# CIN tower kernel: split-residual subtraction moved from VectorE to GpSimd, with the layer activations re-placed between SBUF and PSUM

A Trainium2 kernel in raw Bass, reviewed for correctness before it was run.

## The reference

~~~python
import numpy as np
import jax
import jax.numpy as jnp
def _softmax(x, axis=-1):
    return jax.nn.softmax(x, axis=axis)
def _gelu(x):
    return jax.nn.gelu(x, approximate=True)
def _silu(x):
    return jax.nn.silu(x)
def _sigmoid(x):
    return jax.nn.sigmoid(x)
def _layernorm(x, axis=-1, eps=1e-05):
    m = jnp.mean(x, axis=axis, keepdims=True)
    v = jnp.var(x, axis=axis, keepdims=True)
    return (x - m) / jnp.sqrt(v + eps)
def _scatter_add(tgt, idx, src, axis=0):
    return tgt.at[idx].add(src)
def _segment_sum(src, seg, n):
    return jax.ops.segment_sum(src, seg, n)
kernel_name = 'mk_dlrm_tower_d1_rec_r8_524a89'
def setup_inputs(seed: int=0):
    np.random.seed(seed)
    _w = jnp.asarray
    def _rec_inputs():
        import jax
        import jax.numpy as jnp
        _tk = jax.random.key(seed)
        dense_ctx = jax.random.normal(jax.random.fold_in(_tk, 190), (512, 16), jnp.float32)
        ids = jnp.stack([jax.random.randint(jax.random.fold_in(_tk, 200 + f), (512,), 0, v, jnp.int32) for f, v in enumerate([1250, 1250, 125000, 1250, 1250, 125000, 125000, 12500, 125000, 1000, 1000, 125000, 1000, 1250, 1000, 12500, 1250, 125000, 1000, 12500, 12500, 12500, 1000, 12500, 12500, 1000, 12500, 1000, 125000, 1000, 1000, 1250, 1000, 1250, 12500, 1250, 1250, 1000, 12500])], axis=1)
        tbl_0 = 0.05 * jax.random.normal(jax.random.fold_in(_tk, 500 + 0), (1250, 16), jnp.float32)
        tbl_1 = 0.05 * jax.random.normal(jax.random.fold_in(_tk, 500 + 1), (1250, 16), jnp.float32)
        tbl_2 = 0.05 * jax.random.normal(jax.random.fold_in(_tk, 500 + 2), (125000, 16), jnp.float32)
        tbl_3 = 0.05 * jax.random.normal(jax.random.fold_in(_tk, 500 + 3), (1250, 16), jnp.float32)
        tbl_4 = 0.05 * jax.random.normal(jax.random.fold_in(_tk, 500 + 4), (1250, 16), jnp.float32)
        tbl_5 = 0.05 * jax.random.normal(jax.random.fold_in(_tk, 500 + 5), (125000, 16), jnp.float32)
        tbl_6 = 0.05 * jax.random.normal(jax.random.fold_in(_tk, 500 + 6), (125000, 16), jnp.float32)
        tbl_7 = 0.05 * jax.random.normal(jax.random.fold_in(_tk, 500 + 7), (12500, 16), jnp.float32)
        tbl_8 = 0.05 * jax.random.normal(jax.random.fold_in(_tk, 500 + 8), (125000, 16), jnp.float32)
        tbl_9 = 0.05 * jax.random.normal(jax.random.fold_in(_tk, 500 + 9), (1000, 16), jnp.float32)
        tbl_10 = 0.05 * jax.random.normal(jax.random.fold_in(_tk, 500 + 10), (1000, 16), jnp.float32)
        tbl_11 = 0.05 * jax.random.normal(jax.random.fold_in(_tk, 500 + 11), (125000, 16), jnp.float32)
        tbl_12 = 0.05 * jax.random.normal(jax.random.fold_in(_tk, 500 + 12), (1000, 16), jnp.float32)
        tbl_13 = 0.05 * jax.random.normal(jax.random.fold_in(_tk, 500 + 13), (1250, 16), jnp.float32)
        tbl_14 = 0.05 * jax.random.normal(jax.random.fold_in(_tk, 500 + 14), (1000, 16), jnp.float32)
        tbl_15 = 0.05 * jax.random.normal(jax.random.fold_in(_tk, 500 + 15), (12500, 16), jnp.float32)
        tbl_16 = 0.05 * jax.random.normal(jax.random.fold_in(_tk, 500 + 16), (1250, 16), jnp.float32)
        tbl_17 = 0.05 * jax.random.normal(jax.random.fold_in(_tk, 500 + 17), (125000, 16), jnp.float32)
        tbl_18 = 0.05 * jax.random.normal(jax.random.fold_in(_tk, 500 + 18), (1000, 16), jnp.float32)
        tbl_19 = 0.05 * jax.random.normal(jax.random.fold_in(_tk, 500 + 19), (12500, 16), jnp.float32)
        tbl_20 = 0.05 * jax.random.normal(jax.random.fold_in(_tk, 500 + 20), (12500, 16), jnp.float32)
        tbl_21 = 0.05 * jax.random.normal(jax.random.fold_in(_tk, 500 + 21), (12500, 16), jnp.float32)
        tbl_22 = 0.05 * jax.random.normal(jax.random.fold_in(_tk, 500 + 22), (1000, 16), jnp.float32)
        tbl_23 = 0.05 * jax.random.normal(jax.random.fold_in(_tk, 500 + 23), (12500, 16), jnp.float32)
        tbl_24 = 0.05 * jax.random.normal(jax.random.fold_in(_tk, 500 + 24), (12500, 16), jnp.float32)
        tbl_25 = 0.05 * jax.random.normal(jax.random.fold_in(_tk, 500 + 25), (1000, 16), jnp.float32)
        tbl_26 = 0.05 * jax.random.normal(jax.random.fold_in(_tk, 500 + 26), (12500, 16), jnp.float32)
        tbl_27 = 0.05 * jax.random.normal(jax.random.fold_in(_tk, 500 + 27), (1000, 16), jnp.float32)
        tbl_28 = 0.05 * jax.random.normal(jax.random.fold_in(_tk, 500 + 28), (125000, 16), jnp.float32)
        tbl_29 = 0.05 * jax.random.normal(jax.random.fold_in(_tk, 500 + 29), (1000, 16), jnp.float32)
        tbl_30 = 0.05 * jax.random.normal(jax.random.fold_in(_tk, 500 + 30), (1000, 16), jnp.float32)
        tbl_31 = 0.05 * jax.random.normal(jax.random.fold_in(_tk, 500 + 31), (1250, 16), jnp.float32)
        tbl_32 = 0.05 * jax.random.normal(jax.random.fold_in(_tk, 500 + 32), (1000, 16), jnp.float32)
        tbl_33 = 0.05 * jax.random.normal(jax.random.fold_in(_tk, 500 + 33), (1250, 16), jnp.float32)
        tbl_34 = 0.05 * jax.random.normal(jax.random.fold_in(_tk, 500 + 34), (12500, 16), jnp.float32)
        tbl_35 = 0.05 * jax.random.normal(jax.random.fold_in(_tk, 500 + 35), (1250, 16), jnp.float32)
        tbl_36 = 0.05 * jax.random.normal(jax.random.fold_in(_tk, 500 + 36), (1250, 16), jnp.float32)
        tbl_37 = 0.05 * jax.random.normal(jax.random.fold_in(_tk, 500 + 37), (1000, 16), jnp.float32)
        tbl_38 = 0.05 * jax.random.normal(jax.random.fold_in(_tk, 500 + 38), (12500, 16), jnp.float32)
        _rk = jax.random.fold_in(_tk, 7)
        W_top1 = 0.05 * jax.random.normal(jax.random.fold_in(_tk, 801), (400, 512), jnp.float32)
        W_top2 = 0.0441942 * jax.random.normal(jax.random.fold_in(_tk, 802), (512, 256), jnp.float32)
        W_top3 = 0.0625 * jax.random.normal(jax.random.fold_in(_tk, 803), (256, 1), jnp.float32)
        b_top1 = jnp.zeros((512,), jnp.float32)
        b_top2 = jnp.zeros((256,), jnp.float32)
        return (dense_ctx, ids, tbl_0, tbl_1, tbl_2, tbl_3, tbl_4, tbl_5, tbl_6, tbl_7, tbl_8, tbl_9, tbl_10, tbl_11, tbl_12, tbl_13, tbl_14, tbl_15, tbl_16, tbl_17, tbl_18, tbl_19, tbl_20, tbl_21, tbl_22, tbl_23, tbl_24, tbl_25, tbl_26, tbl_27, tbl_28, tbl_29, tbl_30, tbl_31, tbl_32, tbl_33, tbl_34, tbl_35, tbl_36, tbl_37, tbl_38, W_top1, b_top1, W_top2, b_top2, W_top3)
    dense_ctx, ids, tbl_0, tbl_1, tbl_2, tbl_3, tbl_4, tbl_5, tbl_6, tbl_7, tbl_8, tbl_9, tbl_10, tbl_11, tbl_12, tbl_13, tbl_14, tbl_15, tbl_16, tbl_17, tbl_18, tbl_19, tbl_20, tbl_21, tbl_22, tbl_23, tbl_24, tbl_25, tbl_26, tbl_27, tbl_28, tbl_29, tbl_30, tbl_31, tbl_32, tbl_33, tbl_34, tbl_35, tbl_36, tbl_37, tbl_38, W_top1, b_top1, W_top2, b_top2, W_top3 = _rec_inputs()
    def _L0_rec_setup():
        import jax, jax.numpy as jnp
        import numpy as np
        M_FIELDS = 39
        EMB_D = 16
        UNITS = [128, 128, 128]
        BATCH = 256
        def _cin_forward(x, ws, bs):
            b, m, D = x.shape
            prev = x
            logit = []
            for k in range(len(ws)):
                h = prev.shape[1]
                z = jnp.einsum('bmd,bhd->bdmh', x, prev).reshape(b, D, m * h)
                t = jnp.einsum('bdc,co->bdo', z, ws[k]) + bs[k]
                t = jnp.transpose(t, (0, 2, 1))
                norm = jnp.sqrt(jnp.sum(t * t, axis=(-2, -1), keepdims=True))
                t = t / norm
                logit.append(t)
                prev = t
            return jnp.sum(jnp.concatenate(logit, axis=1), axis=-1)
        key = jax.random.key(seed)
        ks = jax.random.split(key, 4)
        x = jax.random.normal(ks[0], (BATCH, M_FIELDS, EMB_D), dtype=jnp.float32)
        w0 = jax.random.normal(ks[1], (M_FIELDS * M_FIELDS, UNITS[0]), dtype=jnp.float32) * 0.05
        w1 = jax.random.normal(ks[2], (UNITS[0] * M_FIELDS, UNITS[1]), dtype=jnp.float32) * 0.05
        w2 = jax.random.normal(ks[3], (UNITS[1] * M_FIELDS, UNITS[2]), dtype=jnp.float32) * 0.05
        b0 = jnp.zeros((UNITS[0],), dtype=jnp.float32)
        b1 = jnp.zeros((UNITS[1],), dtype=jnp.float32)
        b2 = jnp.zeros((UNITS[2],), dtype=jnp.float32)
        return {'x': x, 'w0': w0, 'w1': w1, 'w2': w2, 'b0': b0, 'b1': b1, 'b2': b2}
    _L0_rec_all = _L0_rec_setup()
    _L0_rec_in = {k: v for k, v in _L0_rec_all.items() if k in ('w0', 'w1', 'w2', 'b0', 'b1', 'b2')}
    del _L0_rec_all
    return {'dense_ctx': dense_ctx, 'ids': ids, 'tbl_0': tbl_0, 'tbl_1': tbl_1, 'tbl_2': tbl_2, 'tbl_3': tbl_3, 'tbl_4': tbl_4, 'tbl_5': tbl_5, 'tbl_6': tbl_6, 'tbl_7': tbl_7, 'tbl_8': tbl_8, 'tbl_9': tbl_9, 'tbl_10': tbl_10, 'tbl_11': tbl_11, 'tbl_12': tbl_12, 'tbl_13': tbl_13, 'tbl_14': tbl_14, 'tbl_15': tbl_15, 'tbl_16': tbl_16, 'tbl_17': tbl_17, 'tbl_18': tbl_18, 'tbl_19': tbl_19, 'tbl_20': tbl_20, 'tbl_21': tbl_21, 'tbl_22': tbl_22, 'tbl_23': tbl_23, 'tbl_24': tbl_24, 'tbl_25': tbl_25, 'tbl_26': tbl_26, 'tbl_27': tbl_27, 'tbl_28': tbl_28, 'tbl_29': tbl_29, 'tbl_30': tbl_30, 'tbl_31': tbl_31, 'tbl_32': tbl_32, 'tbl_33': tbl_33, 'tbl_34': tbl_34, 'tbl_35': tbl_35, 'tbl_36': tbl_36, 'tbl_37': tbl_37, 'tbl_38': tbl_38, 'W_top1': W_top1, 'b_top1': b_top1, 'W_top2': W_top2, 'b_top2': b_top2, 'W_top3': W_top3, 'L0_rec_w0': _L0_rec_in['w0'], 'L0_rec_w1': _L0_rec_in['w1'], 'L0_rec_w2': _L0_rec_in['w2'], 'L0_rec_b0': _L0_rec_in['b0'], 'L0_rec_b1': _L0_rec_in['b1'], 'L0_rec_b2': _L0_rec_in['b2']}
def reference(dense_ctx, ids, tbl_0, tbl_1, tbl_2, tbl_3, tbl_4, tbl_5, tbl_6, tbl_7, tbl_8, tbl_9, tbl_10, tbl_11, tbl_12, tbl_13, tbl_14, tbl_15, tbl_16, tbl_17, tbl_18, tbl_19, tbl_20, tbl_21, tbl_22, tbl_23, tbl_24, tbl_25, tbl_26, tbl_27, tbl_28, tbl_29, tbl_30, tbl_31, tbl_32, tbl_33, tbl_34, tbl_35, tbl_36, tbl_37, tbl_38, W_top1, b_top1, W_top2, b_top2, W_top3, L0_rec_w0, L0_rec_w1, L0_rec_w2, L0_rec_b0, L0_rec_b1, L0_rec_b2):
    import jax
    import jax.numpy as jnp
    def _L0_rec_ref(x, w0, w1, w2, b0, b1, b2):
        import jax, jax.numpy as jnp
        import numpy as np
        M_FIELDS = 39
        EMB_D = 16
        UNITS = [128, 128, 128]
        BATCH = 256
        def _cin_forward(x, ws, bs):
            b, m, D = x.shape
            prev = x
            logit = []
            for k in range(len(ws)):
                h = prev.shape[1]
                z = jnp.einsum('bmd,bhd->bdmh', x, prev).reshape(b, D, m * h)
                t = jnp.einsum('bdc,co->bdo', z, ws[k]) + bs[k]
                t = jnp.transpose(t, (0, 2, 1))
                norm = jnp.sqrt(jnp.sum(t * t, axis=(-2, -1), keepdims=True))
                t = t / norm
                logit.append(t)
                prev = t
            return jnp.sum(jnp.concatenate(logit, axis=1), axis=-1)
        return _cin_forward(x, [w0, w1, w2], [b0, b1, b2])
    e = jnp.stack([tbl_0[ids[:, 0]], tbl_1[ids[:, 1]], tbl_2[ids[:, 2]], tbl_3[ids[:, 3]], tbl_4[ids[:, 4]], tbl_5[ids[:, 5]], tbl_6[ids[:, 6]], tbl_7[ids[:, 7]], tbl_8[ids[:, 8]], tbl_9[ids[:, 9]], tbl_10[ids[:, 10]], tbl_11[ids[:, 11]], tbl_12[ids[:, 12]], tbl_13[ids[:, 13]], tbl_14[ids[:, 14]], tbl_15[ids[:, 15]], tbl_16[ids[:, 16]], tbl_17[ids[:, 17]], tbl_18[ids[:, 18]], tbl_19[ids[:, 19]], tbl_20[ids[:, 20]], tbl_21[ids[:, 21]], tbl_22[ids[:, 22]], tbl_23[ids[:, 23]], tbl_24[ids[:, 24]], tbl_25[ids[:, 25]], tbl_26[ids[:, 26]], tbl_27[ids[:, 27]], tbl_28[ids[:, 28]], tbl_29[ids[:, 29]], tbl_30[ids[:, 30]], tbl_31[ids[:, 31]], tbl_32[ids[:, 32]], tbl_33[ids[:, 33]], tbl_34[ids[:, 34]], tbl_35[ids[:, 35]], tbl_36[ids[:, 36]], tbl_37[ids[:, 37]], tbl_38[ids[:, 38]]], axis=1)
    z = _L0_rec_ref(e, L0_rec_w0, L0_rec_w1, L0_rec_w2, L0_rec_b0, L0_rec_b1, L0_rec_b2)
    z = z.reshape(z.shape[0], -1)
    h = jnp.concatenate([z, dense_ctx], axis=1)
    h = jnp.maximum(h @ W_top1 + b_top1, 0.0)
    h = jnp.maximum(h @ W_top2 + b_top2, 0.0)
    y = h @ W_top3
    return y
_drawn_inputs = setup_inputs
def setup_inputs(seed=0):
    import zlib
    import numpy as np
    out = dict(_drawn_inputs(seed))
    spreads = {'b_top1': (0.0, 0.1),
     'b_top2': (0.0, 0.1),
     'L0_rec_b0': (0.0, 0.1),
     'L0_rec_b1': (0.0, 0.1),
     'L0_rec_b2': (0.0, 0.1)}
    factors = {'tbl_0': 8.0,
     'tbl_1': 8.0,
     'tbl_2': 8.0,
     'tbl_3': 8.0,
     'tbl_4': 8.0,
     'tbl_5': 8.0,
     'tbl_6': 8.0,
     'tbl_7': 8.0,
     'tbl_8': 8.0,
     'tbl_9': 8.0,
     'tbl_10': 8.0,
     'tbl_11': 8.0,
     'tbl_12': 8.0,
     'tbl_13': 8.0,
     'tbl_14': 8.0,
     'tbl_15': 8.0,
     'tbl_16': 8.0,
     'tbl_17': 8.0,
     'tbl_18': 8.0,
     'tbl_19': 8.0,
     'tbl_20': 8.0,
     'tbl_21': 8.0,
     'tbl_22': 8.0,
     'tbl_23': 8.0,
     'tbl_24': 8.0,
     'tbl_25': 8.0,
     'tbl_26': 8.0,
     'tbl_27': 8.0,
     'tbl_28': 8.0,
     'tbl_29': 8.0,
     'tbl_30': 8.0,
     'tbl_31': 8.0,
     'tbl_32': 8.0,
     'tbl_33': 8.0,
     'tbl_34': 8.0,
     'tbl_35': 8.0,
     'tbl_36': 8.0,
     'tbl_37': 8.0,
     'tbl_38': 8.0,
     'L0_rec_w0': 5.954,
     'L0_rec_w1': 8.0,
     'L0_rec_w2': 8.0}
    for name, (base, spread) in spreads.items():
        noise = np.random.default_rng([zlib.crc32(name.encode()), seed]).standard_normal(out[name].shape)
        drawn = base * np.exp(spread * noise) if base else spread * noise
        out[name] = jnp.asarray(drawn.astype(out[name].dtype))
    for name, factor in factors.items():
        out[name] = (out[name] * factor).astype(out[name].dtype)
    return out
~~~

## The kernel before

This version passed the check below.

~~~python
import concourse.bass as bass
import numpy as np
from concourse import mybir
from contextlib import ExitStack
FIELDS = 39
EMB = 16
BATCH = 512
UNITS = 128
TOP1, TOP2 = 512, 256
CB = 32
CHUNKS = BATCH // CB
ROWS = CB * EMB
GATHERS = 10
SLOT_FIELDS = 128 // CB
LAST_SLOTS = FIELDS * CB - (GATHERS - 1) * 128
OFFSETS = (FIELDS + 1) // 2
PER_TILE = 128 // FIELDS
PAIR_TILES = -(-OFFSETS // PER_TILE)
PAIR_ROWS = PER_TILE * FIELDS
LAST_PAIR_ROWS = (OFFSETS - PER_TILE * (PAIR_TILES - 1)) * FIELDS
PAIR_OFFSETS = list(range(1, OFFSETS)) + [0]
GROUP = 3
CIN_GROUPS = [list(range(g, g + GROUP)) for g in range(0, FIELDS, GROUP)]
PAIR_GROUPS = [[0, 1], [2, 3], [4, 5], [6]]
NG, NP = len(CIN_GROUPS), len(PAIR_GROUPS)
PER_BODY = NG + NP + NG
RING = 5
SPLIT = 12
SPLIT_SLOTS = 3
SPLIT_GROUPS = [(1, i) for i in range(SPLIT)] + [(2, i) for i in range(SPLIT)]
PAIRED = (GROUP - 1) * NG
assert len(SPLIT_GROUPS) % SPLIT_SLOTS == 0
assert PER_BODY % RING == 0 and FIELDS % GROUP == 0
SCRATCH_FIELDS = FIELDS + 5 * SLOT_FIELDS
def cin_kernel(nc, idx_in, base_in, table, ctx_t, w0a, w0b, w1, w2, b0, b1, b2,
               w_top1, b_top1, w_top2, b_top2, w_top3, out):
    f32, f32r, i32 = mybir.dt.float32, mybir.dt.float32r, mybir.dt.int32
    ALU, ACT, AX = mybir.AluOpType, mybir.ActivationFunctionType, mybir.AxisListType
    F32_MAX = float(np.finfo(np.float32).max)
    scratch = nc.dram_tensor("x_scratch", [CHUNKS, SCRATCH_FIELDS * CB, EMB], f32, kind="Internal").ap()
    with ExitStack() as ctx:
        def sb(name, shape, dt=f32):
            return ctx.enter_context(nc.sbuf_tensor(name, shape, dt))
        def pb(name):
            return ctx.enter_context(nc.psum_tensor(name, [128, 512], f32))
        def sem(name):
            return ctx.enter_context(nc.semaphore(name))
        ids_sb = sb("ids_sb", [128, CHUNKS * GATHERS], i32)
        base_sb = sb("base_sb", [128, GATHERS], i32)
        idx = sb("idx", [128, 2, GATHERS], i32)
        gathered = sb("gathered", [128, 2, GATHERS, EMB])
        x_rep = sb("x_rep", [128, ROWS])
        x_rot = sb("x_rot", [128, PAIR_TILES, ROWS])
        x_all = sb("x_all", [128, FIELDS, ROWS])
        z = sb("z", [128, RING, GROUP, ROWS])
        ht = sb("ht", [128, 6, ROWS])
        h0 = ht[:, 0:3, :].rearrange("p k n -> p (k n)")
        t = [ht[:, 5 - k, :] for k in range(3)]
        ssq = sb("ssq", [128, 3, CB])
        dsum = sb("dsum", [128, 3, CB])
        root = sb("root", [128, 3, CB])
        r = sb("r", [128, 3, CB])
        ra = sb("ra", [128, 3, CB])
        rb = sb("rb", [128, 3, CB])
        rc = sb("rc", [128, 3, CB])
        ones = sb("ones", [128, 128])
        w0_sb = sb("w0_sb", [128, PAIR_TILES, UNITS])
        w_sb = {k: sb(f"w{k}_sb", [128, PAIRED + NG - SPLIT, UNITS]) for k in (1, 2)}
        w_hi = {k: sb(f"w{k}_hi", [128, SPLIT, UNITS], f32r) for k in (1, 2)}
        w_lo = {k: sb(f"w{k}_lo", [128, SPLIT, UNITS], f32r) for k in (1, 2)}
        z_hi = sb("z_hi", [128, SPLIT_SLOTS, ROWS], f32r)
        z_lo = sb("z_lo", [128, SPLIT_SLOTS, ROWS], f32r)
        bias = sb("bias", [128, 3])
        top3_sb = sb("top3_sb", [128, TOP2 // 128])
        btop1_sb = sb("btop1_sb", [128, TOP1 // 128])
        btop2_sb = sb("btop2_sb", [128, TOP2 // 128])
        z_tiles = z[:, :, :, :].rearrange("p s j n -> p (s j) n")
        w0b_sb = z_tiles[:, RING * GROUP - 2:RING * GROUP, :].rearrange("p a (b o) -> p (a b) o", o=UNITS)
        w_raw = {1: z_tiles[:, RING * GROUP - 5:RING * GROUP - 2, :],
                 2: ht[:, 2:5, :]}
        w_raw = {k: v.rearrange("p a (b o) -> p (a b) o", o=UNITS)[:, 0:SPLIT, :] for k, v in w_raw.items()}
        h1 = x_all[:, 0:TOP1 // 128, :]
        h2 = x_all[:, TOP1 // 128:TOP1 // 128 + TOP2 // 128, :]
        y_sb = x_all[0:1, 6, :]
        top1_sb = x_all[:, 7:10, :]
        top1c_sb = x_all[0:EMB, 10, :]
        ctx_sb = x_all[0:EMB, 11, :]
        top2_sb = x_all[:, 12:14, :].rearrange("p a (b n) -> p (a b) n", n=TOP2)
        acc = [pb("acc0"), pb("acc1"), pb("acc2")]
        norm2 = pb("norm2")
        top_ps = [pb(f"top{n}") for n in range(TOP1 // 128)]
        u = [top_ps[0], top_ps[1], norm2]
        ids_loaded = sem("ids_loaded")
        idx_made = sem("idx_made")
        gather_done = sem("gather_done")
        scratch_written = sem("scratch_written")
        pairs_loaded = sem("pairs_loaded")
        fields_loaded = [sem(f"fields_loaded{g}") for g in range(NG)]
        w0_loaded = sem("w0_loaded")
        w0_folded = sem("w0_folded")
        bias_loaded = sem("bias_loaded")
        w_loaded = {1: sem("w1_loaded"), 2: sem("w2_loaded")}
        top_loaded = sem("top_loaded")
        top_bias_loaded = sem("top_bias_loaded")
        w_hi_made = sem("w_hi_made")
        w_lo_made = sem("w_lo_made")
        hi_ready = sem("hi_ready")
        lo_ready = sem("lo_ready")
        ones_made = sem("ones_made")
        z_ready = sem("z_ready")
        z_used = sem("z_used")
        scaled = [None, sem("scaled1"), sem("scaled2")]
        biased = [sem(f"biased{k}") for k in range(3)]
        squared = [sem(f"squared{k}") for k in range(3)]
        summed = [sem(f"summed{k}") for k in range(3)]
        norm_done = sem("norm_done")
        root_done = sem("root_done")
        r_step = sem("r_step")
        h_ready = sem("h_ready")
        h1_ps = sem("h1_ps")
        h1_done = sem("h1_done")
        h2_ps = sem("h2_ps")
        h2_done = sem("h2_done")
        y_ps = sem("y_ps")
        y_done = sem("y_done")
        y_stored = sem("y_stored")
        PARTS = [slice(0, BATCH - CB), slice(BATCH - CB, BATCH)]
        PAIR_LOADS = 2 * PER_TILE + 1
        R_STEPS = 4
        def group_no(body, i):
            return body * PER_BODY + (NP + i)
        def groups_through(k, chunk):
            if k == 1:
                return group_no(chunk, NG)
            if k == 0:
                return NP if isinstance(chunk, int) and chunk == 0 else group_no(chunk - 1, NG + NP)
            return group_no(chunk, PER_BODY) - (NP if isinstance(chunk, int) and chunk == CHUNKS - 1 else 0)
        def has_split(k, tiles):
            return k > 0 and tiles[0] // GROUP < SPLIT
        def split_no(c, k, i):
            return c * len(SPLIT_GROUPS) + (k - 1) * SPLIT + i
        def split_slot_free(c, k, i):
            before = (k - 1) * SPLIT + i - SPLIT_SLOTS
            if before < 0:
                if isinstance(c, int) and c == 0:
                    return None
                c = c - 1
            k, i = SPLIT_GROUPS[before]
            if k == 1:
                return group_no(c, i + 1)
            return group_no(c, NG + NP + i + 1) - (NP if isinstance(c, int) and c == CHUNKS - 1 else 0)
        def group_at(c, k, i):
            return i if k == 1 else NG + i + (0 if isinstance(c, int) and c == CHUNKS - 1 else NP)
        def over_bodies(eng, body):
            body(0, True, False)
            with eng.Fori(1, CHUNKS - 1) as c:
                body(c, False, False)
            body(CHUNKS - 1, False, True)
        block = ctx.enter_context(nc.Block())
        @block.gpsimd
        def _(pool):
            nc.gpsimd.memset(ones[:, :], 1.0).then_inc(ones_made, 1)
            def make_rows(c, parity):
                nc.gpsimd.tensor_tensor(out=idx[:, parity, :], in0=ids_sb[:, bass.ds(c * GATHERS, GATHERS)],
                                        in1=base_sb[:, :], op=ALU.add).then_inc(idx_made, 1)
            def gather_chunk(c, parity, last=False):
                if not (isinstance(c, int) and c < 1):
                    pool.wait_ge(gather_done, c * (16 * GATHERS))
                if not (isinstance(c, int) and c < 2):
                    pool.wait_ge(scratch_written, (c - 1) * 48)
                pool.wait_ge(idx_made, c + 1)
                if not last:
                    make_rows(c + 1, 1 - parity)
                for j in range(GATHERS):
                    n = 128 if j < GATHERS - 1 else LAST_SLOTS
                    nc.gpsimd.indirect_dma_start(
                        out=gathered[0:n, parity, j, :], out_offset=None, in_=table[:, :],
                        in_offset=bass.IndirectOffsetOnAxis(ap=idx[0:n, parity, j:j + 1], axis=0)
                    ).then_inc(gather_done, 16)
            pool.wait_ge(ids_loaded, 32)
            make_rows(0, 0)
            gather_chunk(0, 0)
            gather_chunk(1, 1)
            with pool.Fori(2, CHUNKS - 3, 2) as c:
                gather_chunk(c, 0)
                gather_chunk(c + 1, 1)
            gather_chunk(CHUNKS - 2, 0)
            gather_chunk(CHUNKS - 1, 1, last=True)
        @block.sync
        def _(sp):
            def store_chunk(c, parity):
                g = gathered[:, parity, :, :]
                dst = scratch[bass.ds(c, 1), :, :].rearrange("c n e -> (c n) e")
                full = (GATHERS - 1) * 128
                sp.dma_start(dst[0:full, :].rearrange("(j p) e -> p j e", p=128),
                             g[:, 0:GATHERS - 1, :]).then_inc(scratch_written, 16)
                sp.dma_start(dst[full:full + LAST_SLOTS, :].rearrange("(j p) e -> p j e", p=LAST_SLOTS),
                             g[0:LAST_SLOTS, GATHERS - 1:GATHERS, :]).then_inc(scratch_written, 16)
                sp.dma_start(dst[FIELDS * CB:SCRATCH_FIELDS * CB, :].rearrange("(j p) e -> p j e", p=128),
                             g[:, 0:5, :]).then_inc(scratch_written, 16)
            def chunk_rows(c):
                return scratch[bass.ds(c, 1), :, :].rearrange("c (m b) e -> (c m) (b e)", b=CB)
            def load_pairs(c):
                rows = chunk_rows(c)
                for kk in range(PER_TILE):
                    at = slice(kk * FIELDS, (kk + 1) * FIELDS)
                    sp.dma_start(x_rep[at, :], rows[0:FIELDS, :]).then_inc(pairs_loaded, 16)
                    tiles = [PAIR_TILES, PAIR_TILES - 1, PAIR_TILES - 1][kk]
                    first = rows[1 + kk:1 + kk + FIELDS, :]
                    window = bass.AP(first.tensor, first.offset,
                                     [[ROWS, FIELDS], [PER_TILE * ROWS, tiles], [1, ROWS]])
                    sp.dma_start(x_rot[at, 0:tiles, :], window).then_inc(pairs_loaded, 16)
                sp.dma_start(x_rot[FIELDS:2 * FIELDS, PAIR_TILES - 1, :],
                             rows[0:FIELDS, :]).then_inc(pairs_loaded, 16)
            def load_fields(c, g):
                rows = chunk_rows(c)[g * GROUP:(g + 1) * GROUP, :].rearrange("m n -> (m n)")
                sp.dma_start(x_all[:, g * GROUP:(g + 1) * GROUP, :].rearrange("p m n -> p (m n)"),
                             rows.partition_broadcast(128)).then_inc(fields_loaded[g], 16)
            sp.dma_start(ids_sb[:, :], idx_in).then_inc(ids_loaded, 16)
            sp.dma_start(base_sb[:, :], base_in).then_inc(ids_loaded, 16)
            sp.wait_ge(gather_done, 16 * GATHERS)
            store_chunk(0, 0)
            sp.wait_ge(scratch_written, 48)
            load_pairs(0)
            for g in range(NG):
                load_fields(0, g)
            sp.wait_ge(gather_done, 2 * 16 * GATHERS)
            store_chunk(1, 1)
            def next_chunk(c, more, parity=0):
                sp.wait_ge(scratch_written, (c + 2) * 48)
                sp.wait_ge(z_ready, c * PER_BODY + (NP if isinstance(c, int) and c == 0 else NP - NG))
                load_pairs(c + 1)
                for g in range(NG):
                    sp.wait_ge(z_ready, group_no(c, NG + NP + g + 1))
                    load_fields(c + 1, g)
                if more:
                    sp.wait_ge(gather_done, (c + 3) * (16 * GATHERS))
                    store_chunk(c + 2, parity)
            next_chunk(0, True)
            with sp.Fori(1, CHUNKS - 3, 2) as c:
                next_chunk(c, True, 1)
                next_chunk(c + 1, True, 0)
            next_chunk(CHUNKS - 3, True, 1)
            next_chunk(CHUNKS - 2, False)
            sp.wait_ge(z_ready, group_no(CHUNKS - 1, NG + 5))
            sp.dma_start(top1_sb, w_top1[0:3 * 128, :].rearrange("(k p) n -> p k n", p=128)).then_inc(top_loaded, 16)
            sp.dma_start(top1c_sb, w_top1[3 * 128:3 * 128 + EMB, :]).then_inc(top_loaded, 16)
            sp.dma_start(ctx_sb, ctx_t).then_inc(top_loaded, 16)
            sp.dma_start(top2_sb, w_top2.rearrange("(k p) n -> p k n", p=128)).then_inc(top_loaded, 16)
            sp.wait_ge(y_done, 1)
            sp.dma_start(out, y_sb[:, :]).then_inc(y_stored, 16)
            sp.wait_ge(y_stored, 16)
        @block.scalar
        def _(act):
            act.dma_start(w0_sb[0:PAIR_ROWS, :, :], w0a).then_inc(w0_loaded, 16)
            act.dma_start(w0b_sb[0:PAIR_ROWS, 0:PAIR_TILES, :], w0b).then_inc(w0_loaded, 16)
            for k, b in enumerate((b0, b1, b2)):
                act.dma_start(bias[:, k:k + 1], b).then_inc(bias_loaded, 16)
            def load_weights(k, w):
                g = w.rearrange("(g j h) o -> h g j o", j=GROUP, h=UNITS)
                act.dma_start(w_raw[k], g[:, 0:SPLIT, GROUP - 1, :]).then_inc(w_loaded[k], 16)
                for j in range(GROUP - 1):
                    act.dma_start(w_sb[k][:, j:PAIRED:GROUP - 1, :], g[:, :, j, :]).then_inc(w_loaded[k], 16)
                act.dma_start(w_sb[k][:, PAIRED:PAIRED + NG - SPLIT, :],
                              g[:, SPLIT:NG, GROUP - 1, :]).then_inc(w_loaded[k], 16)
            def weights_high(k):
                act.wait_ge(w_loaded[k], 16 * (GROUP + 1))
                nc.scalar.activation(w_hi[k][:, :, :], w_raw[k], ACT.Copy).then_inc(w_hi_made, 1)
            load_weights(1, w1)
            weights_high(1)
            act.wait_ge(pairs_loaded, PAIR_LOADS * 16)
            load_weights(2, w2)
            act.dma_start(top3_sb[:, :], w_top3).then_inc(top_bias_loaded, 16)
            act.dma_start(btop1_sb[:, :], b_top1).then_inc(top_bias_loaded, 16)
            act.dma_start(btop2_sb[:, :], b_top2).then_inc(top_bias_loaded, 16)
            act.wait_ge(bias_loaded, 48)
            def finish(k, c):
                if k == 0:
                    act.wait_ge(z_used, groups_through(0, c))
                    src = acc[0][:, :]
                else:
                    act.wait_ge(scaled[k], c + 1)
                    src = u[k][:, :]
                nc.scalar.activation(t[k], src, ACT.Identity, bias=bias[:, k:k + 1]).then_inc(biased[k], 1)
                act.wait_ge(biased[k], c + 1)
                if k == 0 and not (isinstance(c, int) and c == 0):
                    act.wait_ge(summed[0], c)
                nc.scalar.activation(u[k][:, :], t[k], ACT.Square).then_inc(squared[k], 1)
            def roots(n, ks):
                act.wait_ge(norm_done, n + 1)
                if not (isinstance(n, int) and n == 0):
                    act.wait_ge(r_step, n * R_STEPS)
                nc.scalar.activation(root[:, ks[0]:ks[-1] + 1, :],
                                     norm2[:, ks[0] * CB:(ks[-1] + 1) * CB].rearrange("p (k b) -> p k b", b=CB),
                                     ACT.Sqrt).then_inc(root_done, 1)
            def high(c, k, i):
                q = split_no(c, k, i)
                free = split_slot_free(c, k, i)
                if free is not None:
                    act.wait_ge(z_used, free)
                act.wait_ge(z_ready, group_no(c, group_at(c, k, i)) + 1)
                slot = (NP + group_at(c, k, i)) % RING
                nc.scalar.activation(z_hi[:, ((k - 1) * SPLIT + i) % SPLIT_SLOTS, :], z[:, slot, GROUP - 1, :],
                                     ACT.Copy).then_inc(hi_ready, 1)
            def body(c, first, last):
                for i in range(SPLIT):
                    high(c, 1, i)
                    if i == 3 and not first:
                        finish(2, c - 1)
                    if i == 5 and first:
                        weights_high(2)
                finish(1, c)
                for i in range(SPLIT):
                    high(c, 2, i)
                    if i == 1 and not last:
                        finish(0, c + 1)
                    if i == 8:
                        roots(c + 1, [k for k in range(3) if not (k == 0 and last) and not (k == 2 and first)])
            finish(0, 0)
            roots(0, [0])
            over_bodies(act, body)
            finish(2, CHUNKS - 1)
            roots(CHUNKS + 1, [2])
            act.wait_ge(top_bias_loaded, 3 * 16)
            def relu1(part):
                for n in range(TOP1 // 128):
                    act.wait_ge(h1_ps, part * (TOP1 // 128) + n + 1)
                    nc.scalar.activation(h1[:, n, PARTS[part]], top_ps[n][:, PARTS[part]], ACT.Relu,
                                         bias=btop1_sb[:, n:n + 1]).then_inc(h1_done, 1)
            def relu2(part):
                for n in range(TOP2 // 128):
                    act.wait_ge(h2_ps, part * (TOP2 // 128) + n + 1)
                    nc.scalar.activation(h2[:, n, PARTS[part]], acc[n][:, PARTS[part]], ACT.Relu,
                                         bias=btop2_sb[:, n:n + 1]).then_inc(h2_done, 1)
            relu1(0)
            relu1(1)
            relu2(0)
            relu2(1)
            act.wait_ge(y_ps, 1)
            nc.scalar.copy(y_sb[:, :], acc[2][0:1, :]).then_inc(y_done, 1)
        @block.tensor
        def _(pe):
            def use_group(c, i, k, tiles, chunk):
                g = group_no(c, i)
                slot = (NP + i) % RING
                total = PAIR_TILES if k == 0 else FIELDS
                if tiles[0] == 0 and not (isinstance(chunk, int) and chunk == 0):
                    pe.wait_ge(biased[0] if k == 0 else scaled[k], chunk)
                pe.wait_ge(z_ready, g + 1)
                split = has_split(k, tiles)
                for j, tile in enumerate(tiles[:-1] if split else tiles):
                    rows = 128 if k else (LAST_PAIR_ROWS if tile == PAIR_TILES - 1 else PAIR_ROWS)
                    if k == 0:
                        w = w0_sb[0:rows, tile, :]
                    elif j < GROUP - 1:
                        w = w_sb[k][:, tile // GROUP * (GROUP - 1) + j, :]
                    else:
                        w = w_sb[k][:, PAIRED + tile // GROUP - SPLIT, :]
                    mm = nc.tensor.matmul(acc[k][:, :], w, z[0:rows, slot, j, :],
                                          start=(tile == 0), stop=(tile == total - 1))
                if split:
                    n = tiles[0] // GROUP
                    part = ((k - 1) * SPLIT + n) % SPLIT_SLOTS
                    pe.wait_ge(lo_ready, split_no(c, k, n) + 1)
                    for w, x in ((w_lo, z_hi), (w_hi, z_hi), (w_hi, z_lo)):
                        mm = nc.tensor.matmul(acc[k][:, :], w[k][:, n, :], x[:, part, :],
                                              start=False, stop=(x is z_lo and tiles[-1] == total - 1))
                mm.then_inc(z_used, 1)
            def norms(n, ks, chunks):
                for k, ch in zip(ks, chunks):
                    pe.wait_ge(summed[k], ch + 1)
                if not (isinstance(n, int) and n == 0):
                    pe.wait_ge(r_step, n * R_STEPS)
                nc.tensor.matmul(norm2[:, ks[0] * CB:(ks[-1] + 1) * CB], ones[:, :],
                                 ssq[:, ks[0]:ks[-1] + 1, :].rearrange("p k b -> p (k b)"),
                                 start=True, stop=True).then_inc(norm_done, 1)
            def body(c, first, last):
                if first:
                    pe.wait_ge(w_loaded[1], 16 * (GROUP + 1))
                    pe.wait_ge(w_lo_made, 1)
                for i, tiles in enumerate(CIN_GROUPS):
                    use_group(c, i, 1, tiles, c)
                if not last:
                    for i, tiles in enumerate(PAIR_GROUPS):
                        use_group(c, NG + i, 0, tiles, c + 1)
                skip = NP if last else 0
                if first:
                    pe.wait_ge(w_loaded[2], 16 * (GROUP + 1))
                    pe.wait_ge(w_lo_made, 2)
                for i, tiles in enumerate(CIN_GROUPS):
                    use_group(c, NG + NP - skip + i, 2, tiles, c)
                    if i == 5:
                        ks = [k for k in range(3) if not (k == 0 and last) and not (k == 2 and first)]
                        norms(c + 1, ks, [c + 1 - k for k in ks])
            pe.wait_ge(w0_folded, 2)
            pe.wait_ge(ones_made, 1)
            for i, tiles in enumerate(PAIR_GROUPS):
                use_group(0, i - NP, 0, tiles, 0)
            norms(0, [0], [0])
            over_bodies(pe, body)
            pe.wait_ge(top_loaded, 4 * 16)
            pe.wait_ge(top_bias_loaded, 3 * 16)
            N1, N2 = TOP1 // 128, TOP2 // 128
            feats = [(top1c_sb, ctx_sb)] + \
                    [(top1_sb[:, k, :], h0[:, k * BATCH:(k + 1) * BATCH]) for k in range(3)]
            def top1(part, k):
                w, x = feats[k]
                for n in range(N1):
                    if part and k == 0:
                        pe.wait_ge(h1_done, n + 1)
                    mm = nc.tensor.matmul(top_ps[n][:, PARTS[part]], w[:, n * 128:(n + 1) * 128],
                                          x[:, PARTS[part]], start=(k == 0), stop=(k == 3))
                    if k == 3:
                        mm.then_inc(h1_ps, 1)
            def top2(part):
                for k in range(N1):
                    pe.wait_ge(h1_done, part * N1 + k + 1)
                    if part and k == 0:
                        pe.wait_ge(h2_done, N2)
                    for n in range(N2):
                        mm = nc.tensor.matmul(acc[n][:, PARTS[part]], top2_sb[:, k, n * 128:(n + 1) * 128],
                                              h1[:, k, PARTS[part]], start=(k == 0), stop=(k == N1 - 1))
                        if k == N1 - 1:
                            mm.then_inc(h2_ps, 1)
            def top3(part):
                for k in range(N2):
                    pe.wait_ge(h2_done, part * N2 + k + 1)
                    mm = nc.tensor.matmul(acc[2][0:1, PARTS[part]], top3_sb[:, k:k + 1], h2[:, k, PARTS[part]],
                                          start=(k == 0), stop=(k == N2 - 1))
                return mm
            pe.wait_ge(h_ready, CHUNKS + 1)
            for k in range(2):
                top1(0, k)
            norms(CHUNKS + 1, [2], [CHUNKS - 1])
            for k in range(2, 4):
                top1(0, k)
            pe.wait_ge(h_ready, CHUNKS + 2)
            for k in range(4):
                top1(1, k)
            top2(0)
            top2(1)
            top3(0)
            top3(1).then_inc(y_ps, 1)
        @block.vector
        def _(dve):
            def make_group(c, i, k, tiles, chunk):
                g = group_no(c, i)
                slot = (NP + i) % RING
                n = len(tiles)
                if not (isinstance(g, int) and g < RING):
                    dve.wait_ge(z_used, g + 1 - RING)
                if k == 0:
                    if tiles[0] == 0:
                        dve.wait_ge(pairs_loaded, (chunk + 1) * (PAIR_LOADS * 16))
                    rows = LAST_PAIR_ROWS if tiles[-1] == PAIR_TILES - 1 else PAIR_ROWS
                    a = x_rep[0:rows, :]
                    b = x_rot[0:rows, tiles[0]:tiles[0] + n, :]
                else:
                    if k == 1:
                        dve.wait_ge(fields_loaded[i], (chunk + 1) * 16)
                    if tiles[0] == 0:
                        dve.wait_ge(biased[k - 1], chunk + 1)
                    rows = 128
                    a = t[k - 1]
                    b = x_all[:, tiles[0]:tiles[0] + n, :]
                nc.vector.tensor_tensor(out=z[0:rows, slot, 0:n, :], in0=a.unsqueeze(1).to_broadcast([rows, n, ROWS]),
                                        in1=b, op=ALU.mult).then_inc(z_ready, 1)
            def weights_low(k):
                dve.wait_ge(w_hi_made, k)
                nc.vector.tensor_tensor(out=w_lo[k][:, :, :], in0=w_raw[k], in1=w_hi[k][:, :, :].bitcast(f32),
                                        op=ALU.subtract).then_inc(w_lo_made, 1)
            def low(c, k, i):
                if not 0 <= i < SPLIT:
                    return
                part = ((k - 1) * SPLIT + i) % SPLIT_SLOTS
                slot = (NP + group_at(c, k, i)) % RING
                dve.wait_ge(hi_ready, split_no(c, k, i) + 1)
                nc.vector.tensor_tensor(out=z_lo[:, part, :], in0=z[:, slot, GROUP - 1, :],
                                        in1=z_hi[:, part, :].bitcast(f32), op=ALU.subtract).then_inc(lo_ready, 1)
            def scale(k, c, n):
                dve.wait_ge(z_used, groups_through(k, c))
                dve.wait_ge(r_step, n * R_STEPS)
                nc.vector.tensor_tensor(
                    out=u[k][:, :].rearrange("p (b e) -> p b e", e=EMB),
                    in0=acc[k][:, :].rearrange("p (b e) -> p b e", e=EMB),
                    in1=r[:, k - 1, :].unsqueeze(2).to_broadcast([128, CB, EMB]), op=ALU.mult).then_inc(scaled[k], 1)
            def sums(k, c):
                dve.wait_ge(biased[k], c + 1)
                nc.vector.tensor_reduce(dsum[:, k, :], t[k].rearrange("p (b e) -> p b e", e=EMB), AX.X, ALU.add)
                dve.wait_ge(squared[k], c + 1)
                nc.vector.tensor_reduce(ssq[:, k, :], u[k][:, :].rearrange("p (b e) -> p b e", e=EMB),
                                        AX.X, ALU.add).then_inc(summed[k], 1)
            def reciprocals(n, ks):
                s = slice(ks[0], ks[-1] + 1)
                sq = norm2[:, ks[0] * CB:(ks[-1] + 1) * CB].rearrange("p (k b) -> p k b", b=CB)
                dve.wait_ge(root_done, n + 1)
                nc.vector.reciprocal(ra[:, s, :], root[:, s, :]).then_inc(r_step, 1)
                dve.wait_ge(r_step, n * R_STEPS + 1)
                nc.vector.scalar_tensor_tensor(out=rb[:, s, :], in0=sq, scalar=F32_MAX, in1=ra[:, s, :],
                                               op0=ALU.min, op1=ALU.mult).then_inc(r_step, 1)
                dve.wait_ge(r_step, n * R_STEPS + 2)
                nc.vector.scalar_tensor_tensor(out=rc[:, s, :], in0=rb[:, s, :], scalar=-0.5, in1=ra[:, s, :],
                                               op0=ALU.mult, op1=ALU.mult).then_inc(r_step, 1)
                dve.wait_ge(r_step, n * R_STEPS + 3)
                nc.vector.scalar_tensor_tensor(out=r[:, s, :], in0=rc[:, s, :], scalar=1.5, in1=ra[:, s, :],
                                               op0=ALU.add, op1=ALU.mult).then_inc(r_step, 1)
                dve.wait_ge(r_step, n * R_STEPS + 4)
                k0 = ks[0]
                feats = h0[:, bass.ds(n * CB + k0 * (BATCH - CB), (len(ks) - 1) * (BATCH - CB) + CB)]
                feats = bass.AP(feats.tensor, feats.offset, [feats.ap[0], [BATCH - CB, len(ks)], [1, CB]])
                nc.vector.tensor_tensor(out=feats, in0=r[:, s, :], in1=dsum[:, s, :], op=ALU.mult).then_inc(h_ready, 1)
            def body(c, first, last):
                for i, tiles in enumerate(CIN_GROUPS):
                    make_group(c, i, 1, tiles, c)
                    low(c, 1, i - 1)
                    if i == 7 and first:
                        weights_low(2)
                    if i == 3 and not first:
                        scale(2, c - 1, c + 1)
                    if i == 5 and not first:
                        sums(2, c - 1)
                low(c, 1, NG - 1)
                if not last:
                    for i, tiles in enumerate(PAIR_GROUPS):
                        make_group(c, NG + i, 0, tiles, c + 1)
                skip = NP if last else 0
                scale(1, c, c + 1)
                ks = [k for k in range(3) if not (k == 0 and last) and not (k == 2 and first)]
                for i, tiles in enumerate(CIN_GROUPS):
                    make_group(c, NG + NP - skip + i, 2, tiles, c)
                    low(c, 2, i - 1)
                    if i == 1:
                        sums(1, c)
                    if i == 3 and not last:
                        sums(0, c + 1)
                    if i == 10:
                        reciprocals(c + 1, ks)
                low(c, 2, NG - 1)
            dve.wait_ge(w0_loaded, 32)
            full = slice(0, PAIR_TILES - 1)
            nc.vector.tensor_tensor(out=w0_sb[0:PAIR_ROWS, full, :], in0=w0_sb[0:PAIR_ROWS, full, :],
                                    in1=w0b_sb[0:PAIR_ROWS, full, :], op=ALU.add).then_inc(w0_folded, 1)
            nc.vector.tensor_tensor(out=w0_sb[0:FIELDS, PAIR_TILES - 1, :], in0=w0_sb[0:FIELDS, PAIR_TILES - 1, :],
                                    in1=w0b_sb[0:FIELDS, PAIR_TILES - 1, :], op=ALU.add).then_inc(w0_folded, 1)
            dve.wait_ge(w0_folded, 2)
            weights_low(1)
            for i, tiles in enumerate(PAIR_GROUPS):
                make_group(0, i - NP, 0, tiles, 0)
            sums(0, 0)
            reciprocals(0, [0])
            over_bodies(dve, body)
            scale(2, CHUNKS - 1, CHUNKS + 1)
            sums(2, CHUNKS - 1)
            reciprocals(CHUNKS + 1, [2])
def kernel(**inputs):
    import concourse.bacc as bacc
    from concourse.bass_utils import run_bass_kernel_spmd
    def lay(a):
        return np.ascontiguousarray(a)
    tables = [np.asarray(inputs[f"tbl_{f}"]) for f in range(FIELDS)]
    starts = np.concatenate([[0], np.cumsum([a.shape[0] for a in tables])])[:FIELDS].astype(np.int32)
    slot_fields = GATHERS * SLOT_FIELDS
    def slots(a):
        a = a.reshape(CHUNKS, CB, FIELDS).transpose(0, 2, 1)
        a = np.concatenate([a, np.zeros((CHUNKS, slot_fields - FIELDS, CB), a.dtype)], axis=1)
        a = a.reshape(CHUNKS, GATHERS, SLOT_FIELDS * CB)
        return lay(a.transpose(2, 0, 1).reshape(128, CHUNKS * GATHERS))
    order_a = np.zeros((PAIR_ROWS, PAIR_TILES), np.int64)
    order_b = np.zeros((PAIR_ROWS, PAIR_TILES), np.int64)
    for n, k in enumerate(PAIR_OFFSETS):
        for i in range(FIELDS):
            j = (i + k) % FIELDS
            at = (n % PER_TILE * FIELDS + i, n // PER_TILE)
            order_a[at], order_b[at] = i * FIELDS + j, j * FIELDS + i
    w0 = np.asarray(inputs["L0_rec_w0"])
    arrays = {
        "ids": slots(np.asarray(inputs["ids"])),
        "bases": lay(slots(np.broadcast_to(starts, (BATCH, FIELDS)))[:, 0:GATHERS]),
        "table": lay(np.concatenate(tables, axis=0)),
        "ctx_t": lay(np.asarray(inputs["dense_ctx"]).T),
        "w0a": lay(w0[order_a]),
        "w0b": lay(w0[order_b]),
        "w1": lay(inputs["L0_rec_w1"]),
        "w2": lay(inputs["L0_rec_w2"]),
        "b0": lay(np.asarray(inputs["L0_rec_b0"]).reshape(UNITS, 1)),
        "b1": lay(np.asarray(inputs["L0_rec_b1"]).reshape(UNITS, 1)),
        "b2": lay(np.asarray(inputs["L0_rec_b2"]).reshape(UNITS, 1)),
        "w_top1": lay(inputs["W_top1"]),
        "b_top1": lay(np.asarray(inputs["b_top1"]).reshape(TOP1 // 128, 128).T),
        "w_top2": lay(inputs["W_top2"]),
        "b_top2": lay(np.asarray(inputs["b_top2"]).reshape(TOP2 // 128, 128).T),
        "w_top3": lay(np.asarray(inputs["W_top3"]).reshape(TOP2 // 128, 128).T),
    }
    nc = bacc.Bacc("TRN2", target_bir_lowering=False, num_devices=1)
    args = [nc.dram_tensor(f"in_{name}", a.shape, mybir.dt.from_np(a.dtype), kind="ExternalInput").ap()
            for name, a in arrays.items()]
    args.append(nc.dram_tensor("scores", (1, BATCH), mybir.dt.float32, kind="ExternalOutput").ap())
    cin_kernel(nc, *args)
    got = run_bass_kernel_spmd(nc, [{f"in_{name}": a for name, a in arrays.items()}], core_ids=[0])
    return got.results[0]["scores"].reshape(BATCH, 1)
~~~

## The change

The change takes the `z - z_hi` residual off VectorE, which has the most work, and gives it to GpSimd, interleaved there with the embedding gathers. The activations of the first two layers move from SBUF into the PSUM banks `top_ps[2]` and `top_ps[3]`, which are idle until the top MLP. The layer-1 and layer-2 product groups on VectorE then read only one SBUF tensor and compete less with GpSimd for the shared port. `ht` shrinks from six rows to four, and the staging area for `w2` shifts to fit.

~~~diff
--- before.py
+++ after.py
@@ -52,11 +52,10 @@
         x_rep = sb("x_rep", [128, ROWS])
         x_rot = sb("x_rot", [128, PAIR_TILES, ROWS])
         x_all = sb("x_all", [128, FIELDS, ROWS])
         z = sb("z", [128, RING, GROUP, ROWS])
-        ht = sb("ht", [128, 6, ROWS])
+        ht = sb("ht", [128, 4, ROWS])
         h0 = ht[:, 0:3, :].rearrange("p k n -> p (k n)")
-        t = [ht[:, 5 - k, :] for k in range(3)]
         ssq = sb("ssq", [128, 3, CB])
         dsum = sb("dsum", [128, 3, CB])
         root = sb("root", [128, 3, CB])
         r = sb("r", [128, 3, CB])
@@ -76,9 +75,9 @@
         btop2_sb = sb("btop2_sb", [128, TOP2 // 128])
         z_tiles = z[:, :, :, :].rearrange("p s j n -> p (s j) n")
         w0b_sb = z_tiles[:, RING * GROUP - 2:RING * GROUP, :].rearrange("p a (b o) -> p (a b) o", o=UNITS)
         w_raw = {1: z_tiles[:, RING * GROUP - 5:RING * GROUP - 2, :],
-                 2: ht[:, 2:5, :]}
+                 2: ht[:, 1:4, :]}
         w_raw = {k: v.rearrange("p a (b o) -> p (a b) o", o=UNITS)[:, 0:SPLIT, :] for k, v in w_raw.items()}
         h1 = x_all[:, 0:TOP1 // 128, :]
         h2 = x_all[:, TOP1 // 128:TOP1 // 128 + TOP2 // 128, :]
         y_sb = x_all[0:1, 6, :]
@@ -89,8 +88,9 @@
         acc = [pb("acc0"), pb("acc1"), pb("acc2")]
         norm2 = pb("norm2")
         top_ps = [pb(f"top{n}") for n in range(TOP1 // 128)]
         u = [top_ps[0], top_ps[1], norm2]
+        t = [top_ps[2][:, :], top_ps[3][:, :], ht[:, 3, :]]
         ids_loaded = sem("ids_loaded")
         idx_made = sem("idx_made")
         gather_done = sem("gather_done")
         scratch_written = sem("scratch_written")
@@ -176,17 +176,31 @@
                     nc.gpsimd.indirect_dma_start(
                         out=gathered[0:n, parity, j, :], out_offset=None, in_=table[:, :],
                         in_offset=bass.IndirectOffsetOnAxis(ap=idx[0:n, parity, j:j + 1], axis=0)
                     ).then_inc(gather_done, 16)
+            def low(c, k, i):
+                part = ((k - 1) * SPLIT + i) % SPLIT_SLOTS
+                slot = (NP + group_at(c, k, i)) % RING
+                pool.wait_ge(hi_ready, split_no(c, k, i) + 1)
+                nc.gpsimd.tensor_tensor(out=z_lo[:, part, :], in0=z[:, slot, GROUP - 1, :],
+                                        in1=z_hi[:, part, :].bitcast(f32), op=ALU.subtract).then_inc(lo_ready, 1)
+            def body(c, parity, gather=True, last=False):
+                for k in (1, 2):
+                    for i in range(SPLIT):
+                        low(c, k, i)
+                        if k == 1 and i == 5 and gather:
+                            gather_chunk(c + 2, parity, last)
             pool.wait_ge(ids_loaded, 32)
             make_rows(0, 0)
             gather_chunk(0, 0)
             gather_chunk(1, 1)
-            with pool.Fori(2, CHUNKS - 3, 2) as c:
-                gather_chunk(c, 0)
-                gather_chunk(c + 1, 1)
-            gather_chunk(CHUNKS - 2, 0)
-            gather_chunk(CHUNKS - 1, 1, last=True)
+            body(0, 0)
+            with pool.Fori(1, CHUNKS - 4, 2) as c:
+                body(c, 1)
+                body(c + 1, 0)
+            body(CHUNKS - 3, 1, True, True)
+            body(CHUNKS - 2, 0, False)
+            body(CHUNKS - 1, 1, False)
         @block.sync
         def _(sp):
             def store_chunk(c, parity):
                 g = gathered[:, parity, :, :]
@@ -468,16 +482,8 @@
             def weights_low(k):
                 dve.wait_ge(w_hi_made, k)
                 nc.vector.tensor_tensor(out=w_lo[k][:, :, :], in0=w_raw[k], in1=w_hi[k][:, :, :].bitcast(f32),
                                         op=ALU.subtract).then_inc(w_lo_made, 1)
-            def low(c, k, i):
-                if not 0 <= i < SPLIT:
-                    return
-                part = ((k - 1) * SPLIT + i) % SPLIT_SLOTS
-                slot = (NP + group_at(c, k, i)) % RING
-                dve.wait_ge(hi_ready, split_no(c, k, i) + 1)
-                nc.vector.tensor_tensor(out=z_lo[:, part, :], in0=z[:, slot, GROUP - 1, :],
-                                        in1=z_hi[:, part, :].bitcast(f32), op=ALU.subtract).then_inc(lo_ready, 1)
             def scale(k, c, n):
                 dve.wait_ge(z_used, groups_through(k, c))
                 dve.wait_ge(r_step, n * R_STEPS)
                 nc.vector.tensor_tensor(
@@ -511,32 +517,28 @@
                 nc.vector.tensor_tensor(out=feats, in0=r[:, s, :], in1=dsum[:, s, :], op=ALU.mult).then_inc(h_ready, 1)
             def body(c, first, last):
                 for i, tiles in enumerate(CIN_GROUPS):
                     make_group(c, i, 1, tiles, c)
-                    low(c, 1, i - 1)
                     if i == 7 and first:
                         weights_low(2)
                     if i == 3 and not first:
                         scale(2, c - 1, c + 1)
                     if i == 5 and not first:
                         sums(2, c - 1)
-                low(c, 1, NG - 1)
                 if not last:
                     for i, tiles in enumerate(PAIR_GROUPS):
                         make_group(c, NG + i, 0, tiles, c + 1)
                 skip = NP if last else 0
                 scale(1, c, c + 1)
                 ks = [k for k in range(3) if not (k == 0 and last) and not (k == 2 and first)]
                 for i, tiles in enumerate(CIN_GROUPS):
                     make_group(c, NG + NP - skip + i, 2, tiles, c)
-                    low(c, 2, i - 1)
                     if i == 1:
                         sums(1, c)
                     if i == 3 and not last:
                         sums(0, c + 1)
                     if i == 10:
                         reciprocals(c + 1, ks)
-                low(c, 2, NG - 1)
             dve.wait_ge(w0_loaded, 32)
             full = slice(0, PAIR_TILES - 1)
             nc.vector.tensor_tensor(out=w0_sb[0:PAIR_ROWS, full, :], in0=w0_sb[0:PAIR_ROWS, full, :],
                                     in1=w0b_sb[0:PAIR_ROWS, full, :], op=ALU.add).then_inc(w0_folded, 1)
~~~

## The check

The check is the build for the chip, then a run in the instruction-level simulator with its race detector on. The run must end, and the outputs must be finite and agree with the reference within bounds. The ways it can end:

A. it passes
B. a data race: two accesses to the same memory (SBUF, PSUM or DRAM) that nothing orders, a PSUM bank conflict among them
C. a semaphore race: a wait that different increments can meet, or an increment or clear that is not ordered with a wait and can change what the wait sees
D. deadlock or hang: instructions wait on each other for ever, whether the build finds the cycle, the simulator stops, or the run times out
E. NaN or inf turns up in an output or on the way
F. wrong values: finite, but they differ from the reference by more than the check allows
G. a read of memory that was never written or still holds another tile's data, or an access out of bounds
H. the build refuses the kernel: no space, an operand or instruction that the hardware rules do not allow, or a check of the builder such as low-precision accumulation
I. the chip stops the program with an error

## The review, before the run

**GpSimd schedule.** With CHUNKS = 16, `body(0, 0)`, the loop `Fori(1, 12, 2)` (c = 1, 3, ..., 11, two bodies each) and the three tail bodies cover chunks 0 to 15 once. Body c gathers chunk c+2 with the same parity as c. Body 13 gathers chunk 15 with `last=True`, and the last two bodies gather nothing.

**`lo_ready`.** Each body raises it 24 times in `split_no` order. PE waits for `split_no(c, k, n) + 1`, and GpSimd is the only incrementer.

**Deadlock.** Inside body c, `gather_chunk(c + 2)` needs `scratch_written >= (c+1)*48`. That is the store of chunk c, issued at the end of `next_chunk(c-2)`, which depends on products through body c-2 and on the gathers of chunk c, issued midway through body c-2. It also needs the gathers of chunk c+1, issued one body earlier. `next_chunk(c)` in turn waits for the gathers of c+2, issued midway through body c. No cycle was found.

**`z`, `z_hi`, `z_lo`.**
- GpSimd waits on `hi_ready`; ScalarE raised it after waiting on `z_ready`, so the product exists.
- PE waits on `lo_ready` before the split matmuls, and VectorE waits on `z_used` before reusing a ring slot, so GpSimd's read is over by then.
- A `z_lo` slot is free because ScalarE's `high` waited for PE through `split_slot_free`.
- Slot numbers stay fixed because 30 % 5 = 0, and `group_at` handles the last body.

**`ht`.** `w_raw[2]` is now rows 1 to 3, overlapping `h0` rows 1 and 2 and `t[2]`.
- `reciprocals(0, [0])` writes row 0 only.
- Row 1 is first written by `reciprocals(1, [0, 1])`, after `weights_low(2)`: PE waited for `w_lo_made >= 2` before its layer-2 groups, and VectorE waited for `z_used` from those groups; `weights_low(2)` itself waited for `w_hi_made`, so ScalarE's read is over too.
- `t[2]` is first written behind `scaled[2]` in body 1.
- The last feature write ends at 1504 + 32 = 1536, inside `h0`.

**Operand rules.** Each layer-1 and layer-2 product has one PSUM input and one SBUF input. PSUM writes are fp32. GpSimd's operands are all in SBUF. The float32r output on GpSimd is new, a small build risk. The subtraction itself is unchanged.

**End phase.** PE reaches `top1` only after the last `z_ready` waits and `h_ready >= 17`, so every read of `t[0]` and `t[1]` is over before those banks are overwritten.

**PSUM banks of `t[0]` and `t[1]`.** This is the place to trust least. In `finish`, ScalarE writes `t[k]` and raises `biased[k]`. It then waits on that same semaphore and runs `activation(u[k][:, :], t[k], ACT.Square)`, a read of the whole bank. VectorE wakes on the same value: `sums` does `dve.wait_ge(biased[k], c + 1)` and then `tensor_reduce(dsum[:, k, :], t[k]...)`. The `squared[k]` wait comes only after that reduction.

For k = 0, c = 0, both engines become ready at `biased[0] = 1` and read bank `top2` with no order between them. The same happens for every later `sums(0, c+1)`.

For k = 1, the first layer-2 `make_group` waits only for `biased[1]` and reads `top3` while Square reads it.

While `t` was in SBUF, two readers were harmless. The Trainium skill's PSUM page says two engines on one bank and quadrant collide even when both only read. The old code never let ScalarE and VectorE meet in a bank; for example, `reciprocals` reads `norm2` only behind `root_done`. The next Identity write to `t[0]` or `t[1]` is ordered behind the earlier reads, through `z_used` or `scaled`.

What stays uncertain is whether the race detector counts a read against a read in PSUM as a bank conflict. If it needs a write in the pair, the rest looks sound.

Chances: A 30%, B 58%, C 2%, D 3%, E 1%, F 1%, G 1%, H 4%, I 0%.

Forecast: B

## The result

The version failed with a data race.

~~~text
PsumBankConflict: PSUM bank conflict (core 0): Activation READ(top2) and the earlier DVE READ(top2) both use PSUM bank 6, partitions 0-31, and nothing orders them: the earlier instruction is DVE instruction #8 and engine Activation is only synchronized with DVE instructions through #7. Two engines may not access one 2048-byte PSUM bank within the same 32-partition quadrant at the same time, reads included and whether or not their bytes overlap (here partitions 0-127 on DVE and 0-127 on Activation): the bank is one single-ported RAM per partition and the hardware does not arbitrate. On trn2 the NEFF runs to completion and NRT reports TRAINIUM_NC_ERROR_TYPE_PSUM_COLLISION (NRT_EXEC_COMPLETED_WITH_ERR, code 1004), a colliding read can return corrupted data and a colliding Activation or DVE write is mostly dropped; measured for every pairing of a PE write, an Activation read or write and a DVE read or write in one block, clean across quadrants and across banks. Order the two with a semaphore wait, or put them on different banks. (neuron-cc's scheduler fences such pairs, in a pass concourse does not run; Tile serializes the accesses to each PSUM bank.)
Prior Instruction I-2325 : DVE TensorReduce wait:S[biased0]>=1 out=[dt.float32@dsum_set:[[96, 128], [1, 32]]] in=[dt.float32@top2_set:[[512, 128], [16, 32], [1, 16]]] op=AluOpType.add axis=AxisListType.X 
Current Instruction I-1154 : ACT Activation wait:S[biased0]>=1 out=[dt.float32@top0_set:[[512, 128], [1, 512]]] in=[dt.float32@top2_set:[[512, 128], [1, 512]], 0, 1, 0] func=ActivationFunctionType.Square  update:S[squared0]++1
~~~

## The repair

A later version passed the same check. Against the failing version:

~~~diff
--- before.py
+++ after.py
@@ -296,10 +296,9 @@
                     act.wait_ge(scaled[k], c + 1)
                     src = u[k][:, :]
                 nc.scalar.activation(t[k], src, ACT.Identity, bias=bias[:, k:k + 1]).then_inc(biased[k], 1)
-                act.wait_ge(biased[k], c + 1)
                 if k == 0 and not (isinstance(c, int) and c == 0):
                     act.wait_ge(summed[0], c)
-                nc.scalar.activation(u[k][:, :], t[k], ACT.Square).then_inc(squared[k], 1)
+                nc.scalar.activation(u[k][:, :], src, ACT.Square, bias=bias[:, k:k + 1]).then_inc(squared[k], 1)
             def roots(n, ks):
                 act.wait_ge(norm_done, n + 1)
                 if not (isinstance(n, int) and n == 0):
@@ -359,7 +358,7 @@
                 slot = (NP + i) % RING
                 total = PAIR_TILES if k == 0 else FIELDS
                 if tiles[0] == 0 and not (isinstance(chunk, int) and chunk == 0):
-                    pe.wait_ge(biased[0] if k == 0 else scaled[k], chunk)
+                    pe.wait_ge(squared[0] if k == 0 else scaled[k], chunk)
                 pe.wait_ge(z_ready, g + 1)
                 split = has_split(k, tiles)
                 for j, tile in enumerate(tiles[:-1] if split else tiles):
~~~

## Which parts matter

Each of these was run through the same check:

- only the part of the repair at lines 299 to 302 (from `act.wait_ge(biased[k], c + 1)`) of the failing version: passed the check
- only the part of the repair at lines 362 to 362 (from `pe.wait_ge(biased[0] if k == 0 else scaled[k], chunk)`) of the failing version: failed with a data race, as before

## Why

**What the change did.** It moved two of the three activation buffers from SBUF into PSUM banks:

`t = [top_ps[2][:, :], top_ps[3][:, :], ht[:, 3, :]]`

It left the code that reads them alone. In `finish`, ScalarE writes `t[k]` with Identity and raises `biased[k]`. It then runs `act.wait_ge(biased[k], c + 1)` and `nc.scalar.activation(u[k][:, :], t[k], ACT.Square)`. In `sums`, VectorE runs `dve.wait_ge(biased[k], c + 1)` and reduces `t[k]` into `dsum`. Its wait on `squared[k]` comes only after that reduction. One semaphore value therefore releases both readers, and nothing orders one against the other. In SBUF that was harmless; in one PSUM bank it is a conflict.

**How the message comes about.** The PSUM tensors are allocated as `acc0` to `acc2`, `norm2`, then `top0` and on, so `top2` is bank 6. Before `over_bodies`, VectorE issues two `w0` folds, one `weights_low(1)` and four pair groups. That is seven instructions, so the first `tensor_reduce` of `sums(0, 0)` is number 8.

ScalarE enters `finish(0, 0)` after `act.wait_ge(z_used, groups_through(0, c))`, which is 4 here. PE raised those four only after four `z_ready` increments, so ScalarE is ordered behind VectorE through instruction 7. The later wait on `biased[0]` is on ScalarE's own semaphore and adds nothing about VectorE. The tool says exactly this: synchronized "only" through #7, while #8 reads `top2`. Both printed instructions carry `wait:S[biased0]>=1`.

The same shape holds for later chunks, since `act.wait_ge(summed[0], c)` covers only the previous chunk's sums. It also holds for `t[1]` in `top3`, where the first two layer-2 products and the `dsum` reduction of `sums(1, c)` read behind `biased[1]` alone. The tool stopped at the first conflict, so these were not reported.

**What cures it.** The part at lines 299 to 302 passes alone. Square now reads `src` with `bias=bias[:, k:k + 1]`, which computes the same square of `src + bias`. ScalarE's only access to `top2` or `top3` in the layer loop is then the Identity write, and every VectorE read of it waits for `biased[k]`. The overlapping access is gone, so this is a cure. For k = 0, removing `act.wait_ge(biased[k], c + 1)` follows from it, because Square no longer reads what Identity wrote; for k = 1 and 2 Square still overwrites the `u[k]` that Identity reads, and this reason does not cover that pair. No run separates that removal from the new operand.

For k = 0 Square now reads `acc[0]`, which PE overwrites for the next chunk. For k = 1 and 2 it squares `u[k]` in place, and VectorE reads that only behind `squared[k]`.

**What does not matter.** The part at line 362, `biased[0]` to `squared[0]`, fails alone with the same race. Together with the new Square it states the reuse rule for `acc[0]` where it applies, but the order already exists. `norms(c, ...)` in the previous body (`norms(0, [0], [0])` before body 0) made PE wait for `summed[0] >= c + 1`, and that increment came after `squared[0] >= c + 1`. This agrees with the first part passing without it.

The move of `low` to GpSimd, the smaller `ht` and the shifted `w_raw[2]` stay in the passing version and were not at fault.

## On a chip

Yes, it would very likely do harm. The Trainium skill's PSUM page measures ScalarE-read with VectorE-read on one bank and quadrant as a `PSUM_COLLISION` in every execute of a campaign that made the two streams overlap; the run ends with status 1004 and colliding reads mostly return wrong data. This kernel was not run on a chip, but one semaphore value releases both reads, so an overlap is likely.

## The review in hindsight

The forecast was right, and so was the place. The deciding step was to ask which semaphore releases each reader of `t[k]`: "VectorE wakes on the same value". It also noted that "The `squared[k]` wait comes only after that reduction". It named the exact pair the tool printed, Square against the first `tensor_reduce` on `top2`, at k = 0, c = 0.

It left open "whether the race detector counts a read against a read in PSUM as a bank conflict". The tool's text now settles that with "reads included".

One small gap: for k = 1 it listed only the first layer-2 `make_group` as a reader of `top3`. The second group and the `dsum` reduction of `sums(1, c)` also read it before VectorE waits on `squared[1]`. The same repair removes those pairs too.

## What to carry to other kernels

When a buffer moves from SBUF to PSUM, list every access to it, and to whatever shares its bank, again, because two readers on different engines that were harmless in SBUF collide if they meet in one bank and quadrant. For each pair of such accesses on different engines, find a wait that orders one behind the other; two waits that the same increment releases do not order the two readers against each other. One cure is to let one engine recompute from the source instead of reading the shared bank. Then check who may overwrite that source, which is now read for longer, and, if it is in PSUM, who else uses its bank.
